# A change to a kernel

A Trainium2 kernel in raw Bass. Each change is traced through the code before it is run; then its result is given, and at the end why.

## The inputs

From the reference program:

~~~python
kernel_name = 'mk_flamingo_gated_d2_seqx_r4_41f237'
~~~

The reference program's inputs, by name, type and shape:

~~~text
x: float32 [2, 1024, 256]
ctx_1024: float32 [2, 77, 256]
fside_BxSxS2_0: float32 [2, 1024, 77]
g_xattn: float32 [2]
g_ffn: float32 [2]
L0_xattn_w_q: float32 [256, 256]
L0_xattn_w_k: float32 [256, 256]
L0_xattn_w_v: float32 [256, 256]
L0_xattn_w_o: float32 [256, 256]
L0_ffn_w1: float32 [1024, 256]
L0_ffn_w2: float32 [256, 1024]
L1_xattn_Wq: float32 [256, 256]
L1_xattn_bq: float32 [256]
L1_xattn_Wk: float32 [256, 256]
L1_xattn_bk: float32 [256]
L1_xattn_Wv: float32 [256, 256]
L1_xattn_bv: float32 [256]
L1_xattn_Wo: float32 [256, 256]
L1_xattn_bo: float32 [256]
L1_xattn_distance_scaling: float32 []
L1_ffn_router_w: float32 [8, 256]
L1_ffn_router_b: float32 [8]
L1_ffn_w1: float32 [8, 256, 1024]
L1_ffn_b1: float32 [8, 1024]
L1_ffn_w2: float32 [8, 1024, 256]
L1_ffn_b2: float32 [8, 256]
L1_ffn_gamma: float32 [256]
L1_ffn_beta: float32 [256]
~~~

## The kernel

This version passes the check below. Parts that the changes do not touch are left out, as marked.

~~~python
import numpy as np
from contextlib import ExitStack
import concourse.bass as bass
from concourse import mybir
F32, F16 = mybir.dt.float32, mybir.dt.float16
ALU = mybir.AluOpType
ACT = mybir.ActivationFunctionType
AX = mybir.AxisListType
B, S, D, H, KEYS, HID = 2, 1024, 256, 16, 77, 1024
HD = D // H
N = B * S
NT = N // 128
UR = 256
NU = N // UR
UPB = NU // B
DK = D // 128
FK = HID // 128
HH = H // 2
TPH = 5
KR = -(-HH * KEYS // TPH)
KC = KR * TPH
VW = HD + 1
VH0 = [t * KR // KEYS for t in range(TPH)]
VHN = [min(HH, ((t + 1) * KR - 1) // KEYS + 1) - VH0[t] for t in range(TPH)]
SLOTS = max(VHN)
M0 = 128 - 2 * H
SX = 16.0
SW = 16.0
SY = SX * SW
SK = 16.0
SSC = SY * SK / HD ** -0.5
SM = 1024.0
SV = 64.0
SONE = SV / SX
SHIFT = 8.0
MAGIC = 1.5 * 2.0 ** 23
EPS = 1e-5
def build(nc, io):
    es = ExitStack()
    with es:
        def sb(name, shape, dt=F32):
            return es.enter_context(nc.sbuf_tensor(name, shape, dt))
        def sem(name):
            return es.enter_context(nc.semaphore(name))
# ... lines 45 to 54 left out
        wraw = {}
# ... lines 56 to 77 left out
        NSC = 5
# ... lines 79 to 91 left out
        v32 = sb("v32", [KEYS, B, D])
# ... lines 93 to 113 left out
        hq = wspace[:, 0].rearrange("p a b c -> p (a b c)").bitcast(F16).rearrange("p (a j n) -> p a j n", a=2, j=2)
        ham = sb("ham", [128, 4, 2]); dq2 = sb("dq2", [128, NT])
        hqT = wspace[:, 1].rearrange("p a b c -> p (a b c)").bitcast(F16).rearrange("p (a j c r) -> p a j c r", a=2, j=2, c=FK)
        eh32 = h32[:, :, :].rearrange("p a (b c r) -> p (a b) c r", b=2, c=2)
        ehT = [t[:, 0:2 * FK * UR].rearrange("p (a c r) -> p a c r", a=2, c=FK) for t in pp]
        y32, xgb = [hq1[:, i, :].rearrange("p (a j d) -> p a j d", a=2, j=2) for i in (0, 1)]
        ps = [es.enter_context(nc.psum_tensor(f"ps{i}", [128, 512], F32)) for i in range(2)]
        psD2 = es.enter_context(nc.psum_tensor("psD", [128, 2, 512], F32))
        psBE = es.enter_context(nc.psum_tensor("psBE", [128, 2, 512], F32))
        psT = [es.enter_context(nc.psum_tensor(f"psT{i}", [128, 512], F32)) for i in range(2)]
        psQ, psG = ps
        psD = [psD2[:, i, :] for i in range(2)]
        def hps(n):
            return (psD2, psBE)[n % 2][:, :, :].rearrange("p b c -> p (b c)")
        def hTps(j):
            return (psT[0], psQ)[j][:, :].bitcast(F16)[:, 0:FK * 128].rearrange("p (c r) -> p c r", c=FK)
        def xT_bank(u):
            return psT[1] if u < NU - 3 else psT[0]
        def eps_(n):
            return (psD2[:, 0, :], psD2[:, 1, :], psQ, psT[1])[n % 4]
        d_x = [sem(f"d_x{u}") for u in range(NU)]
        d_ctx = sem("d_ctx"); d_row = sem("d_row"); d_col = sem("d_col")
        d_w = {k: sem(f"d_w{k[1]}{k[0]}") for k in wraw}
        d_tw1 = sem("d_tw1"); d_tw2 = sem("d_tw2"); d_ew1 = sem("d_ew1"); d_ew2 = sem("d_ew2")
# ... lines 138 to 151 left out
            def __init__(self, tag, names):
                self.s = {n: sem(f"{n}_{tag}") for n in names.split()}
            def __getitem__(self, n):
                return self.s[n]
        A = [Stage(f"a{l}", "pq pm pmT psc ppv poT pwo pxT qhi qlo mx ms mTc exp phi plo norm oTh oTl res app xn q1 xTh xTl")
             for l in (0, 1)]
        F = Stage("f0", "pm1 phT pm2 pxT gelu amax q1 hq hTc res xn xb xTh xTl")
        E = Stage("f1", "pm1 pm2 relu hlo y xgb xb out")
        L0 = Stage("l0", "xn pxT xTh xTl")
        C_ONES, C_ID, C_HMASK, C_SEL, C_VM, C_MIND, C_ID16, C_IDM = range(1, 9)
        def ge(eng, s, n):
            if n > 0:
                eng.wait_ge(s, n)
        def parts(tile, u):
            return [t[:, :, u * UR:(u + 1) * UR] for t in tile]
# ... lines 167 to 196 left out
        def _(pool):
            def link(i):
                n_pool[0] += 1
                i.then_inc(c_pool, 1)
                pool.wait_ge(c_pool, n_pool[0])
            def diag(t, v):
                link(nc.gpsimd.memset(t[:, :], 0.0))
                nc.gpsimd.affine_select(out=t[:, :], in_=t[:, :], compare_op=ALU.not_equal, fill=v, base=0,
                                        pattern=[[-1, 128]], channel_multiplier=1).then_inc(s_const, 1)
            def keys_low(l):
                pool.wait_ge(s_ks, l + 1)
                for c in range(DK):
                    for b in range(B):
                        i = nc.gpsimd.tensor_tensor(
                            kt[l][1][:, c, b, 0:HH * KEYS].rearrange("p (h k) -> p h k", h=HH),
                            ksp[1][:, c:c + 1, b * KEYS:(b + 1) * KEYS].to_broadcast([128, HH, KEYS]),
                            hmask[:, :].unsqueeze(2).to_broadcast([128, HH, KEYS]), ALU.mult)
                i.then_inc(s_ktl, 1)
            def rsqrt(n):
                pool.wait_ge(s_var, n + 1)
                nc.gpsimd.tensor_tensor(lns[:, n % 4, 1, :], lns[:, n % 4, 0, :], mhalf[:, :], ALU.pow).then_inc(s_rs, 1)
            nc.gpsimd.memset(epsc[:, 1:2], 1e-9)
            nc.gpsimd.memset(epsc[:, 3:4], MAGIC)
            def normalise(n, out, u, scale):
                rsqrt(n)
                g = lns[:, n % 4, :, :]
                pool.wait_ge(s_rs, n + 1)
                link(nc.gpsimd.tensor_tensor(g[:, 2, :], g[:, 1, :], g[:, 1, :], ALU.mult))
                link(nc.gpsimd.tensor_tensor(g[:, 3, :], g[:, 0, :], g[:, 2, :], ALU.mult))
                link(nc.gpsimd.tensor_scalar(g[:, 4, :], g[:, 3, :], -0.5 * scale, 1.5 * scale, ALU.mult, ALU.add))
                link(nc.gpsimd.tensor_tensor(g[:, 5, :], g[:, 4, :], g[:, 1, :], ALU.mult))
                link(nc.gpsimd.tensor_tensor(out, xs[:, 2 * u:2 * u + 2, :],
                                             mv[:, n % 4, :, 0:1].to_broadcast([128, 2, D]), ALU.subtract))
                return nc.gpsimd.tensor_tensor(out, out, g[:, 5, :].unsqueeze(2).to_broadcast([128, 2, D]), ALU.mult)
# ... lines 231 to 277 left out
            def plo_unit(l, u):
                a = A[l]
                for r in range(5):
                    n = 5 * u + r
                    pool.wait_ge(a["phi"], n + 1)
                    ge(pool, a["ppv"], 2 * (u - 1))
                    nc.gpsimd.tensor_tensor(pl[:, u % 2, 2 * r:2 * r + 2, :], p32[:, n % 4, :, :],
                                            ph[:, u % 2, 2 * r:2 * r + 2, :], ALU.subtract).then_inc(a["plo"], 1)
# ... lines 286 to 296 left out
                    ge(pool, A[0]["xn"], 2 * u - 2)
                    normalise(NU + u, xn[:, u % 2, :, :], u, 1.0).then_inc(A[0]["app"], 1)
            pool.wait_ge(s_gsc, 3)
            for u in range(NU):
                if u == 0:
                    pool.wait_ge(A[0]["xn"], 2 * NU)
                if u == 2:
                    pool.wait_ge(A[0]["psc"], 5 * NU)
                    keys_low(1)
                ge(pool, F["pxT"], u - 1)
                normalise(2 * NU + u, xn[:, u % 2, :, :], u, SX).then_inc(F["xn"], 1)
                nc.gpsimd.tensor_tensor(xs[:, 2 * u:2 * u + 2, :], xs[:, 2 * u:2 * u + 2, :],
                                        orow[:, 0:1, :].to_broadcast([128, 2, D]), ALU.add).then_inc(F["xb"], 1)
# ... lines 310 to 327 left out
        def _(act):
# ... lines 329 to 334 left out
            act.dma_start(b1_c[:, :], io["b1"]).then_inc(d_col, 16)
            act.dma_start(bv_r[:, :], io["bv"]).then_inc(d_col, 16)
            def tables_kv(l):
                act.wait_ge(s_kp, l + 1)
                ge(act, s_ks, l)
                for c in range(DK):
                    src = psD[0][:, c * 256:c * 256 + B * KEYS]
                    if l == 0:
                        i = a_(k32[:, c, :], src, ACT.Copy, scale=SK)
                    else:
                        i = a_(k32[:, c, :], src, ACT.Identity, scale=SK, bias=bks[:, c:c + 1])
                i.then_inc(s_k32, 1)
                act.wait_ge(s_vp, l + 1)
                ge(act, s_v, l)
                a_(v32[:, :, :], psD[1][0:KEYS, :].rearrange("p (b d) -> p b d", b=B), ACT.Copy, scale=SV).then_inc(s_v32, 1)
            def xT_hi(stage, u, bank=psT[1]):
                act.wait_ge(stage["pxT"], u + 1)
                a_(xT[0][:, :, u * UR:(u + 1) * UR], bank[:, :].rearrange("p (c r) -> p c r", c=DK),
                   ACT.Copy).then_inc(stage["xTh"], 1)
            act.wait_ge(s_const, C_ONES)
            a_(epsc[:, 0:1], epsc[:, 1:2], ACT.Copy)
            tables_kv(0)
            for u in (0, 1):
                w = "qo"[u]
                act.wait_ge(d_w[0, w], 16)
                a_(whl[0, w][0][:, :, :], wraw[0, w][:, :, :], ACT.Copy, scale=SW).then_inc(s_sph, 1)
                xT_hi(L0, u, psT[u])
            act.wait_ge(d_row, 16 * 7)
            a_(gate[:, :], bc[:, 0:4], ACT.Tanh).then_inc(s_gate, 1)
            def setup(s, r):
                if s < 3 and r == (2 if s == 0 else 4):
                    xT_hi(L0, 2 * s + 2, psT[0])
                if s == 0 and r in (0, 2):
                    k = r // 2
                    raw, w, d = ((tw1_raw, tw1, d_tw1), (tw2_raw, tw2, d_tw2))[k]
                    act.wait_ge(d, 16)
                    a_(w[:, :, :], raw[:, :, :], ACT.Abs, accum_out=wsum[:, k:k + 1]).then_inc(s_abs, 1)
                if s in (3, 4) and r in (1, 2, 4, 5):
                    i = {1: 0, 2: 1, 4: 2, 5: 3}[r]
# ... lines 374 to 377 left out
                    raw = tw_raw[:, k, i * 512:(i + 1) * 512]
                    a_(raw, raw, ACT.Identity, scale=wrs[:, k:k + 1], bias=epsc[:, 3:4]).then_inc(s_tr, 1)
                t = slice(r // 3 * NT // 2, (r // 3 + 1) * NT // 2)
                c = slice(r // 3 * N // 2, (r // 3 + 1) * N // 2)
# ... lines 382 to 385 left out
                if s == 6 and r in (1, 4):
                    act.wait_ge(s_bm, 1)
                    a_(bT[0][:, c], distT[:, c], ACT.Copy, scale=dcol[0:KEYS, 0:1]).then_inc(s_bt, 1)
                if s in (4, 5) and r == 3:
                    w = "qo"[s - 4]
                    act.wait_ge(d_w[1, w], 16)
                    a_(whl[1, w][0][:, :, :], wraw[1, w][:, :, :], ACT.Copy, scale=SW).then_inc(s_sph, 1)
            def expert_weights(s, r):
                raw, w, d = ((ew1_raw, ew1, d_ew1), (ew2_raw, ew2, d_ew2))[s - 2]
                if r == 1:
                    act.wait_ge(d, 16)
                n = w[0].shape[1] // 2
                i = r // 3
                a_(w[0][:, i * n:(i + 1) * n, :], raw[:, i * n:(i + 1) * n, :], ACT.Copy, scale=SW).then_inc(s_sph, 1)
            def attn_slot(l, s):
                a = A[l]
                u = s - 1
                if 0 <= u < NU:
                    act.wait_ge(a["pmT"], u + 1)
                    ge(act, a["psc"], 5 * (u - 1))
                    o = mT[M0:, u % 2, :] if l == 0 else bmT[M0:, u * UR:(u + 1) * UR]
                    a_(o, psT[1][0:2 * H, 0:UR // 2].bitcast(F16), ACT.Copy).then_inc(a["mTc"], 1)
                u = s
                if u < NU:
                    act.wait_ge(a["pq"], u + 1)
                    ge(act, a["psc"], 5 * (u - 1))
                    for c in range(DK):
                        if l == 0:
                            i = a_(q[0][:, u % 2, c, :], psQ[:, c * UR:(c + 1) * UR], ACT.Copy)
                        else:
                            i = a_(q[0][:, u % 2, c, :], psQ[:, c * UR:(c + 1) * UR], ACT.Identity, bias=bqs[:, c:c + 1])
                    i.then_inc(a["qhi"], 1)
                for r in range(6):
                    if l == 0:
                        setup(s, r)
                    if l == 1 and s in (2, 3) and r in (1, 4):
                        expert_weights(s, r)
                    u = s - 1
                    n = 5 * u + r
                    if r < 5 and 0 <= u < NU:
                        act.wait_ge(a["psc"], n + 1)
                        ge(act, a["plo"], n - 3)
                        a_(p32[:, n % 4, :, :], psD[n % 2][0:KR, :].rearrange("p (t r) -> p t r", t=2),
                           ACT.Exp, scale=1.0 / SSC).then_inc(a["exp"], 1)
                    if r > 0 and 0 <= u < NU:
                        n -= 1
                        act.wait_ge(a["exp"], n + 1)
                        ge(act, a["ppv"], 2 * (u - 1))
                        a_(ph[:, u % 2, 2 * r - 2:2 * r, :], p32[:, n % 4, :, :], ACT.Copy).then_inc(a["phi"], 1)
                    u = s - 3
                    if r == 2 and 0 <= u < NU:
                        act.wait_ge(a["poT"], u + 1)
                        ge(act, a["pwo"], u - 1)
                        a_(oT[0][:, u % 2, :, :], psT[0][:, :].rearrange("p (c r) -> p c r", c=DK),
                           ACT.Copy).then_inc(a["oTh"], 1)
                    u = s - 5
                    if r == 1 and l == 0 and 0 <= u < NU:
                        act.wait_ge(a["xn"], 2 * u + 1)
                        for j in (0, 1):
                            i = a_(xn[:, u % 2, j, :], xn[:, u % 2, j, :], ACT.Identity, scale=am[:, 2, j:j + 1],
                                   bias=epsc[:, 3:4])
                        i.then_inc(a["q1"], 1)
                u = s - 5
                if 0 <= u < NU:
                    if l == 0:
                        act.wait_ge(a["pxT"], u + 1)
                        a_(xT[0][:, :, u * UR:(u + 1) * UR],
                           psT[0][:, 0:256].bitcast(F16).rearrange("p (c r) -> p c r", c=DK),
                           ACT.Copy).then_inc(a["xTh"], 1)
                    else:
                        xT_hi(a, u, psT[0])
            def ternary_first(s):
                f = F
                u = s
                if u < NU:
                    for j in (0, 1):
                        n = 2 * u + j
                        act.wait_ge(f["pm1"], n + 1)
                        if u > 0:
                            act.wait_ge(f["amax"], u)
                            act.wait_ge(f["q1"], 2 * u)
                        a_(h32[:, j, :], hps(n), ACT.Gelu, scale=dq1[:, n:n + 1]).then_inc(f["gelu"], 1)
                u = s - 1
                if 0 <= u < NU:
                    for j in (0, 1):
                        act.wait_ge(f["phT"], 2 * u + j + 1)
                        ge(act, f["pm2"], u - 1)
                        a_(hqT[:, u % 2, j, :, :], hTps(j), ACT.Copy).then_inc(f["hTc"], 1)
            def ternary_second(s):
                f = F
                u = s
                if u < NU:
                    for j in (0, 1):
                        n = 2 * u + j
                        act.wait_ge(f["amax"], u + 1)
                        ge(act, f["hq"], n - 1)
                        a_(hq1[:, j, :], h32[:, j, :], ACT.Identity, scale=ham[:, 2, j:j + 1], bias=epsc[:, 3:4]).then_inc(f["q1"], 1)
                u = s - 4
                if 0 <= u < NU:
                    xT_hi(f, u, xT_bank(u))
            def ternary_slot(s):
                ternary_first(s)
                ternary_second(s)
# ... lines 489 to 497 left out
                        c = 2 * r + i2
                        i = a_(eh32[:, n % 4, i2, :], eps_(n)[:, i2 * UR:(i2 + 1) * UR], ACT.Relu,
                               scale=1.0 / SW, bias=b1s[:, c:c + 1])
                    i.then_inc(e["relu"], 1)
            def expert_out(u):
                pass
            for s in range(NU + 2):
                attn_slot(0, s)
                if s < 3:
                    xT_hi(L0, 2 * s + 3, psT[0])
                if s == 0:
                    act.wait_ge(d_dist, 32)
                    a_(distN[:, :, :], distN[:, :, :], ACT.Ln, bias=epsc[:, 1:2]).then_inc(s_ln, 1)
                    a_(distT[:, :], distT[:, :], ACT.Ln, bias=epsc[0:KEYS, 1:2]).then_inc(s_ln, 1)
                if s == NU:
                    tables_kv(1)
            for s in (0, 1, 2):
                ternary_first(s)
                attn_slot(0, NU + 2 + s)
                ternary_second(s)
            for s in range(3, NU + 1):
                ternary_slot(s)
            attn_slot(1, 0)
            ternary_slot(NU + 1)
            attn_slot(1, 1)
            ternary_slot(NU + 2)
            attn_slot(1, 2)
# ... lines 525 to 541 left out
        def _(dve):
            v = nc.vector
            def link(i):
                n_dve[0] += 1
                i.then_inc(c_dve, 1)
                dve.wait_ge(c_dve, n_dve[0])
            def stats(n, src, eps=EPS):
                for j in (0, 1):
                    i = v.bn_stats(st[:, n % 4, j, :], src[:, j, :])
                link(i)
                for j in (0, 1):
                    i = v.bn_aggr(mv[:, n % 4, j, :], st[:, n % 4, j, :])
                link(i)
                v.tensor_scalar(lns[:, n % 4, 0, :], mv[:, n % 4, :, 1], eps, None, ALU.add).then_inc(s_var, 1)
            def refine(n, scale):
                g = lns[:, n % 4, :, :]
                dve.wait_ge(s_rs, n + 1)
                link(v.tensor_tensor(g[:, 2, :], g[:, 1, :], g[:, 1, :], ALU.mult))
                link(v.tensor_tensor(g[:, 3, :], g[:, 0, :], g[:, 2, :], ALU.mult))
                link(v.tensor_scalar(g[:, 4, :], g[:, 3, :], -0.5 * scale, 1.5 * scale, ALU.mult, ALU.add))
                link(v.tensor_tensor(g[:, 5, :], g[:, 4, :], g[:, 1, :], ALU.mult))
                return g[:, 5, :]
            def apply(n, out, src, r):
                for j in (0, 1):
                    i = v.tensor_scalar(out[:, j, :], src[:, j, :], mv[:, n % 4, j, 0:1], r[:, j:j + 1],
                                        ALU.subtract, ALU.mult)
                return i
            def xT_lo(stage, u, bank=psT[1]):
                dve.wait_ge(stage["xTh"], u + 1)
                v.tensor_tensor(xT[1][:, :, u * UR:(u + 1) * UR], bank[:, :].rearrange("p (c r) -> p c r", c=DK),
                                xT[0][:, :, u * UR:(u + 1) * UR], ALU.subtract).then_inc(stage["xTl"], 1)
            def split_keys(l):
                dve.wait_ge(s_k32, l + 1)
                ge(dve, s_ktl, l)
                link(v.tensor_copy(ksp[0][:, :, :], k32[:, :, :]))
                v.tensor_tensor(ksp[1][:, :, :], k32[:, :, :], ksp[0][:, :, :], ALU.subtract).then_inc(s_ks, 1)
            def keys_high(l, i):
                c, b = divmod(i, B)
                if l == 1 and i == 0:
                    dve.wait_ge(A[0]["psc"], 5 * NU)
                v.tensor_tensor(kt[l][0][:, c, b, 0:HH * KEYS].rearrange("p (h k) -> p h k", h=HH),
                                ksp[0][:, c:c + 1, b * KEYS:(b + 1) * KEYS].to_broadcast([128, HH, KEYS]),
                                hmask[:, :].unsqueeze(2).to_broadcast([128, HH, KEYS]), ALU.mult).then_inc(s_kt, 1)
            def tables_v(l, step):
                if step == 0:
                    dve.wait_ge(s_v32, l + 1)
                    ge(dve, s_vop, 4 * l)
                    link(v.tensor_copy(vsp[0][:, :, 0:D], v32[:, :, :]))
                    v.tensor_tensor(vsp[1][:, :, 0:D], v32[:, :, :], vsp[0][:, :, 0:D], ALU.subtract).then_inc(s_v, 1)
                    return
                b, hf = divmod(step - 1, 2)
                dve.wait_ge(s_vop, 4 * l + step)
                for p in (0, 1):
                    src = psG[0:KR, p * 240:(p + 1) * 240].rearrange("p (t s d) -> p t s d", t=TPH, s=SLOTS)
                    i = v.tensor_tensor((vo, vlo)[p][l][:, b, hf, :, :, 0:HD], src,
                                        vm[:, :, :].unsqueeze(3).to_broadcast([KR, TPH, SLOTS, HD]), ALU.mult)
                i.then_inc(s_vo, 1)
                v.tensor_scalar(vo[l][:, b, hf, :, :, HD], vm[:, :, :], SM * SONE, None, ALU.mult).then_inc(s_vo, 1)
            def ln0_stats(u):
                dve.wait_ge(d_x[u], 16)
                stats(u, xs[:, 2 * u:2 * u + 2, :])
            def ln0_apply(u, r):
                ge(dve, L0["pxT"], u - 1)
                apply(u, xn[:, u % 2, :, :], xs[:, 2 * u:2 * u + 2, :], r).then_inc(L0["xn"], 1)
            def split_low(k, raw, hl):
                dve.wait_ge(s_sph, k)
                v.scalar_tensor_tensor(hl[1][:, :, :], raw[:, :, :], SW, hl[0][:, :, :],
                                       ALU.mult, ALU.subtract).then_inc(s_spl, 1)
# ... lines 610 to 623 left out
            def ln0_steps(s, r):
                u = 2 * s + 2 + r // 3
                if r % 3 == 2 and u + 2 < NU:
                    ln0_stats(u + 2)
                if r == (3 if s == 0 else 5):
                    xT_lo(L0, 2 * s + 2, psT[0])
# ... lines 630 to 647 left out
            def ternary_scales():
                dve.wait_ge(s_wsp, 1)
                link(v.tensor_scalar(ws[:, :], psG[:, 0:2], 1.0 / (D * HID), EPS, ALU.mult, ALU.max))
                v.tensor_scalar(ws127[:, :], ws[:, :], 1.0 / 127.0, None, ALU.mult)
                v.reciprocal(wrs[:, :], ws[:, :]).then_inc(s_ws, 1)
            def ternary_round(k, i):
                raw, w = [t[:, :, :].rearrange("p c n -> p (c n)")[:, i * 512:(i + 1) * 512]
                          for t in ((tw1_raw, tw1), (tw2_raw, tw2))[k]]
                dve.wait_ge(s_tr, 4 * k + i + 1)
                link(v.tensor_scalar(raw, raw, MAGIC, 1.0, ALU.subtract, ALU.min))
                v.tensor_scalar(w, raw, -1.0, None, ALU.max).then_inc(s_tw, 1)
            def bias_low(i):
                c = slice(i * N // 2, (i + 1) * N // 2)
                dve.wait_ge(s_bt, i + 1)
                v.scalar_tensor_tensor(bT[1][:, c], distT[:, c], dcol[0:KEYS, 0:1], bT[0][:, c], ALU.mult,
                                       ALU.subtract).then_inc(s_bias, 1)
            def expert_weights_low(k, i):
                raw, w = ((ew1_raw, ew1), (ew2_raw, ew2))[k]
                c = slice(i * w[0].shape[1] // 2, (i + 1) * w[0].shape[1] // 2)
                dve.wait_ge(s_sph, 4 + 2 * k + i + 1)
                v.scalar_tensor_tensor(w[1][:, c, :], raw[:, c, :], SW, w[0][:, c, :], ALU.mult,
                                       ALU.subtract).then_inc(s_spl, 1)
# ... lines 670 to 683 left out
            def later_stages(l, s):
                if l == 0 and 4 <= s < 8:
                    for i in (0, 1):
                        ternary_round(*divmod(2 * (s - 4) + i, 4))
                if l == 0 and s in (5, 6):
                    split_low(s - 2, wraw[1, "qo"[s - 5]], whl[1, "qo"[s - 5]])
                if l == 0 and s in (7, 8):
                    bias_low(s - 7)
                if l == 1 and 3 <= s < 7:
                    expert_weights_low(*divmod(s - 3, 2))
            def attn_slot(l, s, guess0):
                a = A[l]
                u = s
                if u < NU:
                    dve.wait_ge(a["qhi"], u + 1)
                    for c in range(DK):
                        if l == 0:
                            i = v.tensor_tensor(q[1][:, u % 2, c, :], psQ[:, c * UR:(c + 1) * UR], q[0][:, u % 2, c, :], ALU.subtract)
                        else:
                            i = v.scalar_tensor_tensor(q[1][:, u % 2, c, :], psQ[:, c * UR:(c + 1) * UR], bqs[:, c:c + 1],
                                                       q[0][:, u % 2, c, :], ALU.add, ALU.subtract)
                    i.then_inc(a["qlo"], 1)
                for r in range(6):
                    j, k = divmod(r, 3)
# ... lines 708 to 762 left out
            def ternary_first(s):
                f = F
                u = s
                if u < NU:
                    g = ham
                    for j in (0, 1):
                        n = 2 * u + j
                        dve.wait_ge(f["gelu"], n + 1)
                        i = v.tensor_reduce(g[:, 0, j:j + 1], h32[:, j, :], AX.X, ALU.max, apply_absolute_value=True)
                    link(i)
                    link(v.tensor_scalar(g[:, 1, :], g[:, 0, :], EPS, None, ALU.max))
                    link(v.reciprocal(g[:, 3, :], g[:, 1, :]))
                    ge(dve, f["q1"], 2 * u)
                    v.tensor_scalar(dq2[:, 2 * u:2 * u + 2], g[:, 1, :], ws127[:, 1:2], gate[:, 2:3], ALU.mult, ALU.mult)
                    v.tensor_scalar(g[:, 2, :], g[:, 3, :], 127.0, None, ALU.mult).then_inc(f["amax"], 1)
            def ternary_second(s):
                f = F
                u = s
                if u < NU:
                    for j in (0, 1):
                        n = 2 * u + j
                        dve.wait_ge(f["q1"], n + 1)
                        ge(dve, f["phT"], n - 3)
                        v.tensor_scalar(hq[:, u % 2, j, :], hq1[:, j, :], MAGIC, None, ALU.subtract).then_inc(f["hq"], 1)
                u = s - 2
                if 0 <= u < NU:
                    x_u = xs[:, 2 * u:2 * u + 2, :]
                    dve.wait_ge(f["pm2"], u + 1)
                    for j in (0, 1):
                        n = 2 * u + j
                        i = v.scalar_tensor_tensor(x_u[:, j, :], psG[:, j * D:(j + 1) * D], dq2[:, n:n + 1],
                                                   x_u[:, j, :], ALU.mult, ALU.add)
                    i.then_inc(f["res"], 1)
                    dve.wait_ge(f["res"], u + 1)
                    stats(2 * NU + u, x_u)
                u = s - 4
                if 0 <= u < NU:
                    xT_lo(f, u, xT_bank(u))
            def ternary_slot(s):
                ternary_first(s)
                ternary_second(s)
            def expert_hidden(u):
                e = E
                dve.wait_ge(A[1]["ppv"], min(2 * (NU - 1 + u), 2 * NU))
                for r in range(4):
                    n = 4 * u + r
                    dve.wait_ge(e["relu"], n + 1)
                    ge(dve, e["pm2"], u - 1)
                    link(v.tensor_copy(ehT[0][:, u % 2, 2 * r:2 * r + 2, :], eh32[:, n % 4, :, :]))
                    v.tensor_tensor(ehT[1][:, u % 2, 2 * r:2 * r + 2, :], eh32[:, n % 4, :, :],
                                    ehT[0][:, u % 2, 2 * r:2 * r + 2, :], ALU.subtract).then_inc(e["hlo"], 1)
            def expert_out(u):
                e = E
                n = 4 * NU + u
                y = y32[:, u % 2, :, :]
                dve.wait_ge(e["pm2"], u + 1)
                dve.wait_ge(e["xb"], u + 1)
                ge(dve, d_out[u % 2], 16 * (u // 2))
                v.scalar_tensor_tensor(y, xnk[:, 2 * u:2 * u + 2, :], SY / SX, psG[:, :].rearrange("p (j d) -> p j d", j=2),
                                       ALU.mult, ALU.add).then_inc(e["y"], 1)
                dve.wait_ge(e["y"], u + 1)
                stats(n, y, EPS * SY * SY)
                r = refine(n, 1.0)
                link(apply(n, y, y, r))
                link(v.tensor_tensor(y, y, gg[:, :].unsqueeze(1).to_broadcast([128, 2, D]), ALU.mult))
                dve.wait_ge(e["xgb"], u + 1)
                v.tensor_tensor(y, y, xgb[:, u % 2, :, :], ALU.add).then_inc(e["out"], 1)
            for s in range(NU + 2):
                attn_slot(0, s, NU)
                if s < 3:
                    xT_lo(L0, 2 * s + 3, psT[0])
                if s == 0:
                    split_low(2, wraw[0, "o"], whl[0, "o"])
                    tables_v(0, 0)
                if s == 2:
                    ternary_scales()
            for s in (0, 1, 2):
                ternary_first(s)
                attn_slot(0, NU + 2 + s, NU)
                ternary_second(s)
            for s in range(3, NU + 1):
                ternary_slot(s)
                if s == 3:
                    split_keys(1)
                if 4 <= s < 8:
                    keys_high(1, s - 4)
                if s == 7:
                    tables_v(1, 0)
            attn_slot(1, 0, 3 * NU)
            ternary_slot(NU + 1)
            attn_slot(1, 1, 3 * NU)
            ternary_slot(NU + 2)
# ... lines 855 to 872 left out
        def _(pe):
            mm, tr = nc.tensor.matmul, nc.tensor.transpose
            def x_transposes(src, done, bank=psT[1]):
                for j in (0, 1):
                    for c in range(DK):
                        i = tr(bank[:, c * UR + j * 128:c * UR + j * 128 + 128], src[:, j, c * 128:(c + 1) * 128], id32[:, :])
                i.then_inc(done, 1)
            def tables_kv(l):
                pe.wait_ge(d_ctx, 16)
                pe.wait_ge(d_w[l, "k"], 16)
                if l == 1:
                    pe.wait_ge(A[0]["exp"], 5 * NU)
                for c in range(DK):
                    for k in range(DK):
                        i = mm(psD[0][:, c * 256:c * 256 + B * KEYS], wraw[l, "k"][:, k, c * 128:(c + 1) * 128],
                               ctxT[:, k, :], start=(c == 0 and k == 0), stop=(c == k == DK - 1))
                i.then_inc(s_kp, 1)
                pe.wait_ge(d_w[l, "v"], 16)
                if l == 1:
                    pe.wait_ge(d_col, 16 * 4)
                for b in range(B):
                    o = psD[1][0:KEYS, b * D:(b + 1) * D]
                    for k in range(DK):
                        i = mm(o, ctxT[:, k, b * KEYS:(b + 1) * KEYS], wraw[l, "v"][:, k, :],
                               start=(b == 0 and k == 0), stop=(b == 1 and k == DK - 1 and l == 0))
                    if l == 1:
                        i = mm(o, ones32[0:1, 0:KEYS], bv_r[:, :], start=False, stop=(b == 1))
                i.then_inc(s_vp, 1)
# ... lines 901 to 910 left out
                        h0 = hf * HH + VH0[t]
                        i = mm(psG[0:KR, p * 240 + t * 48:p * 240 + t * 48 + 48], sel[:, t * KR:(t + 1) * KR],
                               vsp[p][:, b, h0 * HD:(h0 + SLOTS) * HD], start=(p == 0 and t == 0), stop=(p == 1 and t == TPH - 1))
                i.then_inc(s_vop, 1)
            def ln0_transposes(u):
                pe.wait_ge(L0["xn"], u + 1)
                if u > 1:
                    pe.wait_ge(L0["xTh"], u)
                    pe.wait_ge(L0["xTl"], u)
                x_transposes(xn[:, u % 2, :, :], L0["pxT"], psT[1] if u == 1 else psT[0])
            tables_kv(0)
            pe.wait_ge(s_const, C_ID)
            ln0_transposes(0)
            ln0_transposes(1)
            def scores(l, u, r):
                a, b = A[l], u // UPB
                if r == 0:
                    pe.wait_ge(a["qhi"], u + 1)
                    pe.wait_ge(a["qlo"], u + 1)
                    pe.wait_ge(a["mTc"], u + 1)
                    if u == 0:
                        pe.wait_ge(s_v32, l + 1)
                        pe.wait_ge(s_ktl, l + 1)
                n = 5 * u + r
                ge(pe, a["exp"], n - 1)
                for k in (0, 1):
                    hf, t = divmod(2 * r + k, TPH)
                    o = psD[n % 2][0:KR, k * UR:(k + 1) * UR]
# ... lines 939 to 970 left out
            def values(l, u):
# ... lines 972 to 975 left out
                pe.wait_ge(a["plo"], 5 * u + 5)
                pe.wait_ge(a["mx"], min(6 * (u + 3), 6 * NU))
                for j in (0, 1):
                    rows_ = slice(j * 128, (j + 1) * 128)
# ... lines 980 to 1007 left out
            def queries(l, u):
                a = A[l]
                ge(pe, a["qhi"], u)
                ge(pe, a["qlo"], u)
                xh, xl = parts(xT, u)
                w = whl[l, "q"]
                for c in range(DK):
                    for k in range(DK):
                        for x_, w_ in ((xh, 0), (xl, 0), (xh, 1)):
                            i = mm(psQ[:, c * UR:(c + 1) * UR], w[w_][:, k, c * 128:(c + 1) * 128], x_[:, k, :],
                                   start=(c == 0 and k == 0 and x_ is xh and w_ == 0), stop=(c == k == DK - 1 and w_ == 1))
                i.then_inc(a["pq"], 1)
            def input_transposed(l, u):
# ... lines 1021 to 1024 left out
                ge(pe, a["oTl"], min(s - 2, NU))
                pe.wait_ge(a["xn"], (2 if l == 0 else 1) * (u + 1))
                ge(pe, a["xTh"], u)
                if l == 1:
                    ge(pe, a["xTl"], u)
                if l == 0:
                    ge(pe, F["hTc"], 2 * (s - NU - 2) - 1)
                    for j in (0, 1):
                        for c in range(DK):
                            i = tr(psT[0][:, (c * UR + j * 128) // 2:(c * UR + j * 128) // 2 + 64].bitcast(F16),
                                   xq[:, u % 2, j, c * 128:(c + 1) * 128], id16[:, :])
                    i.then_inc(a["pxT"], 1)
                else:
                    x_transposes(xnk[:, 2 * u:2 * u + 2, :], a["pxT"], psT[0])
            def outputs_transposed(l, u):
                a = A[l]
                if not 0 <= u < NU:
                    return
                if u == 0:
                    pe.wait_ge((L0, F)[l]["xTl"], NU)
                pe.wait_ge(a["norm"], 2 * u + 2)
                ge(pe, a["xTh"], u - 2)
                if l == 1:
                    ge(pe, a["xTl"], u - 2)
                ge(pe, a["oTh"], u)
                ge(pe, a["oTl"], u)
                for j in (0, 1):
                    for c in range(DK):
# ... lines 1053 to 1055 left out
            def attn_slot(l, s):
                    a = A[l]
                    u = s - 1
                    if 0 <= u < NU:
                        pe.wait_ge(a["ms"], u + 1)
                        ge(pe, a["mTc"], u)
                        if l == 1 and u == 0:
                            pe.wait_ge(F["xTl"], NU - 3)
                        if l == 0 and u == 0:
                            pe.wait_ge(s_const, C_ID16)
                            pe.wait_ge(L0["xTl"], 2)
                        for j in (0, 1):
                            i = tr(psT[1][0:2 * H, j * 64:(j + 1) * 64].bitcast(F16), mhl[:, u % 2, j, :], id16[:, :])
                        i.then_inc(a["pmT"], 1)
                    if s < NU:
                        before(l, s)
                        queries(l, s)
                    for r in range(6):
                        if r < 5 and 0 <= s - 1 < NU:
                            scores(l, s - 1, r)
                        if s < NU:
                            maxima(l, s, r)
                        if r == 1:
                            outputs_transposed(l, s - 3)
                        if s == 1 and 1 <= r < 5:
                            tables_vo(l, r - 1)
                        if l == 0 and s < 3 and r == (1 if s == 0 else 3):
                            ln0_transposes(2 * s + 2)
                    if 0 <= s - 3 < NU:
                        if s == 3 and l == 0:
                            pe.wait_ge(s_spl, 2)
                            pe.wait_ge(s_ws, 1)
                        project(l, s - 3)
                    input_transposed(l, s - 5)
                    if 0 <= s - 2 < NU:
                        values(l, s - 2)
                    if l == 0 and s < 3:
                        ln0_transposes(2 * s + 3)
            def before(l, u):
                pe.wait_ge((L0, F)[l]["xTl"], u + 1)
                if u == 0:
                    pe.wait_ge(s_spl, (1, 4)[l])
                    if l == 1:
                        pe.wait_ge(s_const, C_IDM)
                        pe.wait_ge(s_bias, 2)
                        pe.wait_ge(F["hTc"], 2 * NU)
                        pe.wait_ge(F["gelu"], 2 * NU)
                if u == 2 and l == 0:
                    pe.wait_ge(s_abs, 2)
                    pe.wait_ge(s_vo, 8)
                    mm(psG[:, 0:2], ones32[:, :], wsum[:, :], start=True, stop=True).then_inc(s_wsp, 1)
            def ternary_first(s):
                f = F
                if s == 0:
                    pe.wait_ge(s_tw, 8)
                    pe.wait_ge(A[0]["norm"], 2 * NU)
                    pe.wait_ge(s_k32, 2)
                    pe.wait_ge(s_v32, 2)
                if s == 2:
                    pe.wait_ge(A[0]["res"], NU)
                u = s
                if u < NU:
                    for j in (0, 1):
                        n = 2 * u + j
                        pe.wait_ge(A[0]["xTh"], u + 1)
                        ge(pe, f["gelu"], n - 1)
                        for c in (0, 1):
                            for k in range(DK):
                                i = mm(hps(n)[:, c * 512:(c + 1) * 512], xT[0][:, k, n * 128:(n + 1) * 128],
                                       tw1[:, k, c * 512:(c + 1) * 512], start=(k == 0), stop=(k == DK - 1))
                        i.then_inc(f["pm1"], 1)
                u = s - 1
                if 0 <= u < NU:
                    for j in (0, 1):
                        n = 2 * u + j
                        pe.wait_ge(f["hq"], n + 1)
                        pe.wait_ge(A[0]["xTh"], min(u + 6, NU))
                        ge(pe, f["hTc"], 2 * u - 1 + j)
                        for c in range(FK):
                            i = tr(hTps(j)[:, c, :], hq[:, u % 2, j, c * 128:(c + 1) * 128], id16[:, :])
                        i.then_inc(f["phT"], 1)
            def ternary_second(s):
                f = F
                u = s - 2
                if 0 <= u < NU:
                    pe.wait_ge(f["hTc"], 2 * u + 2)
                    ge(pe, f["res"], u)
                    for j in (0, 1):
                        for c in range(FK):
                            i = mm(psG[:, j * D:(j + 1) * D], hqT[:, u % 2, j, c, :], tw2[:, c, :],
                                   start=(j == 0 and c == 0), stop=(j == 1 and c == FK - 1))
                    i.then_inc(f["pm2"], 1)
                u = s - 4
                if 0 <= u < NU:
                    pe.wait_ge(f["xn"], u + 1)
                    if u == NU - 3:
                        pe.wait_ge(f["hTc"], 2 * NU)
                    ge(pe, f["xTh"], u)
                    ge(pe, f["xTl"], u)
                    x_transposes(xn[:, u % 2, :, :], f["pxT"], xT_bank(u))
            def ternary_slot(s):
                ternary_first(s)
                ternary_second(s)
            def expert_hidden(u):
                e = E
                if u == 0:
                    pe.wait_ge(s_spl, 8)
                    pe.wait_ge(A[1]["qlo"], NU)
                    pe.wait_ge(A[1]["mTc"], NU)
                pe.wait_ge(A[1]["xTl"], u + 1)
                xh, xl = parts(xT, u)
                for r in range(4):
                    n = 4 * u + r
                    ge(pe, e["relu"], n - 3)
                    if n < 2:
                        pe.wait_ge(A[1]["exp"], 5 * NU)
                    for i2 in (0, 1):
                        c = slice((2 * r + i2) * 128, (2 * r + i2 + 1) * 128)
# ... lines 1174 to 1179 left out
            def expert_out(u):
                e = E
                if u == 0:
                    pe.wait_ge(A[1]["res"], NU)
                pe.wait_ge(e["hlo"], 4 * u + 4)
                ge(pe, e["y"], u)
                for j in (0, 1):
                    o = psG[:, j * D:(j + 1) * D]
                    for c in range(FK):
                        for x_, w_ in ((0, 0), (0, 1), (1, 0)):
                            i = mm(o, ehT[x_][:, u % 2, c, j * 128:(j + 1) * 128], ew2[w_][:, c, :],
                                   start=(j == 0 and c == 0 and x_ == 0 and w_ == 0),
                                   stop=(j == 1 and c == FK - 1 and x_ == 1))
                i.then_inc(e["pm2"], 1)
            for s in range(NU + 2):
                attn_slot(0, s)
                if s == NU:
                    tables_kv(1)
            for s in (0, 1, 2):
                ternary_first(s)
                attn_slot(0, NU + 2 + s)
                ternary_second(s)
            for s in range(3, NU + 1):
                ternary_slot(s)
            attn_slot(1, 0)
            ternary_slot(NU + 1)
            attn_slot(1, 1)
            ternary_slot(NU + 2)
            attn_slot(1, 2)
# ... lines 1209 to 1224 left out
_OUT = ((B, S, D), "float32")
def kernel(**inputs):
# ... lines 1227 to 1247 left out
    io = {k: nc.dram_tensor(f"in_{k}", v.shape, mybir.dt.from_np(v.dtype), kind="ExternalInput").ap()
          for k, v in arrays.items()}
    io["out"] = nc.dram_tensor("out_0", (N, D), F32, kind="ExternalOutput").ap()
# ... lines 1251 to 1254 left out
~~~

## The check

Each version is built for the chip and then run in the instruction-level simulator with its race detector on. The run must end, and the outputs must be finite and agree with the reference within bounds. A version can fail by a data race, a semaphore race, a deadlock, NaN or inf, wrong values, a read of memory that it has not written, or a refusal by the build. The simulator fills memory that was never written with NaN and refuses most reads of bytes that still belong to an earlier tile.

## Change 1, to the kernel above

~~~diff
--- before.py
+++ after.py
@@ -117,18 +117,18 @@
         eh32 = h32[:, :, :].rearrange("p a (b c r) -> p (a b) c r", b=2, c=2)
         ehT = [t[:, 0:2 * FK * UR].rearrange("p (a c r) -> p a c r", a=2, c=FK) for t in pp]
         y32, xgb = [hq1[:, i, :].rearrange("p (a j d) -> p a j d", a=2, j=2) for i in (0, 1)]
-        ps = [es.enter_context(nc.psum_tensor(f"ps{i}", [128, 512], F32)) for i in range(2)]
-        psD2 = es.enter_context(nc.psum_tensor("psD", [128, 2, 512], F32))
-        psBE = es.enter_context(nc.psum_tensor("psBE", [128, 2, 512], F32))
-        psT = [es.enter_context(nc.psum_tensor(f"psT{i}", [128, 512], F32)) for i in range(2)]
-        psQ, psG = ps
+        def psum(name, banks):
+            return es.enter_context(nc.psum_tensor(name, [128, banks, 512], F32))
+        psD2, psBE, psR, psS = psum("psD", 2), psum("psBE", 2), psum("psR", 2), psum("psS", 2)
         psD = [psD2[:, i, :] for i in range(2)]
+        psQ, psG = psR[:, 0, :], psS[:, 0, :]
+        psT = [psS[:, 1, :], psR[:, 1, :]]
         def hps(n):
-            return (psD2, psBE)[n % 2][:, :, :].rearrange("p b c -> p (b c)")
+            return (psD2, psR)[n % 2][:, :, :].rearrange("p b c -> p (b c)")
         def hTps(j):
-            return (psT[0], psQ)[j][:, :].bitcast(F16)[:, 0:FK * 128].rearrange("p (c r) -> p c r", c=FK)
+            return (psT[0], psBE[:, 0, :])[j][:, :].bitcast(F16)[:, 0:FK * 128].rearrange("p (c r) -> p c r", c=FK)
         def xT_bank(u):
-            return psT[1] if u < NU - 3 else psT[0]
+            return psBE[:, 1, :] if u < NU - 3 else psT[0]
         def eps_(n):
             return (psD2[:, 0, :], psD2[:, 1, :], psQ, psT[1])[n % 4]
         d_x = [sem(f"d_x{u}") for u in range(NU)]
@@ -300,7 +300,7 @@
             for u in range(NU):
                 if u == 0:
                     pool.wait_ge(A[0]["xn"], 2 * NU)
-                if u == 2:
+                if u == 3:
                     pool.wait_ge(A[0]["psc"], 5 * NU)
                     keys_low(1)
                 ge(pool, F["pxT"], u - 1)
@@ -338,7 +338,7 @@
                 act.wait_ge(s_kp, l + 1)
                 ge(act, s_ks, l)
                 for c in range(DK):
-                    src = psD[0][:, c * 256:c * 256 + B * KEYS]
+                    src = psQ[:, c * 256:c * 256 + B * KEYS]
                     if l == 0:
                         i = a_(k32[:, c, :], src, ACT.Copy, scale=SK)
                     else:
@@ -346,7 +346,7 @@
                 i.then_inc(s_k32, 1)
                 act.wait_ge(s_vp, l + 1)
                 ge(act, s_v, l)
-                a_(v32[:, :, :], psD[1][0:KEYS, :].rearrange("p (b d) -> p b d", b=B), ACT.Copy, scale=SV).then_inc(s_v32, 1)
+                a_(v32[:, :, :], psT[1][0:KEYS, :].rearrange("p (b d) -> p b d", b=B), ACT.Copy, scale=SV).then_inc(s_v32, 1)
             def xT_hi(stage, u, bank=psT[1]):
                 act.wait_ge(stage["pxT"], u + 1)
                 a_(xT[0][:, :, u * UR:(u + 1) * UR], bank[:, :].rearrange("p (c r) -> p c r", c=DK),
@@ -456,6 +456,8 @@
                         xT_hi(a, u, psT[0])
             def ternary_first(s):
                 f = F
+                if s == 0:
+                    act.wait_ge(s_bias, 2)
                 u = s
                 if u < NU:
                     for j in (0, 1):
@@ -501,7 +503,7 @@
                     i.then_inc(e["relu"], 1)
             def expert_out(u):
                 pass
-            for s in range(NU + 2):
+            for s in range(NU + 1):
                 attn_slot(0, s)
                 if s < 3:
                     xT_hi(L0, 2 * s + 3, psT[0])
@@ -511,11 +513,11 @@
                     a_(distT[:, :], distT[:, :], ACT.Ln, bias=epsc[0:KEYS, 1:2]).then_inc(s_ln, 1)
                 if s == NU:
                     tables_kv(1)
-            for s in (0, 1, 2):
+            for s in range(4):
                 ternary_first(s)
-                attn_slot(0, NU + 2 + s)
+                attn_slot(0, NU + 1 + s)
                 ternary_second(s)
-            for s in range(3, NU + 1):
+            for s in range(4, NU + 1):
                 ternary_slot(s)
             attn_slot(1, 0)
             ternary_slot(NU + 1)
@@ -687,8 +689,8 @@
                         ternary_round(*divmod(2 * (s - 4) + i, 4))
                 if l == 0 and s in (5, 6):
                     split_low(s - 2, wraw[1, "qo"[s - 5]], whl[1, "qo"[s - 5]])
-                if l == 0 and s in (7, 8):
-                    bias_low(s - 7)
+                if l == 0 and s in (6, 7):
+                    bias_low(s - 6)
                 if l == 1 and 3 <= s < 7:
                     expert_weights_low(*divmod(s - 3, 2))
             def attn_slot(l, s, guess0):
@@ -827,7 +829,7 @@
                 link(v.tensor_tensor(y, y, gg[:, :].unsqueeze(1).to_broadcast([128, 2, D]), ALU.mult))
                 dve.wait_ge(e["xgb"], u + 1)
                 v.tensor_tensor(y, y, xgb[:, u % 2, :, :], ALU.add).then_inc(e["out"], 1)
-            for s in range(NU + 2):
+            for s in range(NU + 1):
                 attn_slot(0, s, NU)
                 if s < 3:
                     xT_lo(L0, 2 * s + 3, psT[0])
@@ -836,16 +838,16 @@
                     tables_v(0, 0)
                 if s == 2:
                     ternary_scales()
-            for s in (0, 1, 2):
+            for s in range(4):
                 ternary_first(s)
-                attn_slot(0, NU + 2 + s, NU)
+                attn_slot(0, NU + 1 + s, NU)
                 ternary_second(s)
-            for s in range(3, NU + 1):
+            for s in range(4, NU + 1):
                 ternary_slot(s)
-                if s == 3:
+                if s == 4:
                     split_keys(1)
-                if 4 <= s < 8:
-                    keys_high(1, s - 4)
+                if 5 <= s < 9:
+                    keys_high(1, s - 5)
                 if s == 7:
                     tables_v(1, 0)
             attn_slot(1, 0, 3 * NU)
@@ -881,17 +883,18 @@
                 pe.wait_ge(d_ctx, 16)
                 pe.wait_ge(d_w[l, "k"], 16)
                 if l == 1:
-                    pe.wait_ge(A[0]["exp"], 5 * NU)
+                    pe.wait_ge(A[0]["qlo"], NU)
+                    pe.wait_ge(A[0]["mTc"], NU)
                 for c in range(DK):
                     for k in range(DK):
-                        i = mm(psD[0][:, c * 256:c * 256 + B * KEYS], wraw[l, "k"][:, k, c * 128:(c + 1) * 128],
+                        i = mm(psQ[:, c * 256:c * 256 + B * KEYS], wraw[l, "k"][:, k, c * 128:(c + 1) * 128],
                                ctxT[:, k, :], start=(c == 0 and k == 0), stop=(c == k == DK - 1))
                 i.then_inc(s_kp, 1)
                 pe.wait_ge(d_w[l, "v"], 16)
                 if l == 1:
                     pe.wait_ge(d_col, 16 * 4)
                 for b in range(B):
-                    o = psD[1][0:KEYS, b * D:(b + 1) * D]
+                    o = psT[1][0:KEYS, b * D:(b + 1) * D]
                     for k in range(DK):
                         i = mm(o, ctxT[:, k, b * KEYS:(b + 1) * KEYS], wraw[l, "v"][:, k, :],
                                start=(b == 0 and k == 0), stop=(b == 1 and k == DK - 1 and l == 0))
@@ -914,6 +917,8 @@
                 i.then_inc(s_vop, 1)
             def ln0_transposes(u):
                 pe.wait_ge(L0["xn"], u + 1)
+                if u == 1:
+                    pe.wait_ge(s_v32, 1)
                 if u > 1:
                     pe.wait_ge(L0["xTh"], u)
                     pe.wait_ge(L0["xTl"], u)
@@ -929,7 +934,8 @@
                     pe.wait_ge(a["qlo"], u + 1)
                     pe.wait_ge(a["mTc"], u + 1)
                     if u == 0:
-                        pe.wait_ge(s_v32, l + 1)
+                        if l == 1:
+                            pe.wait_ge(F["gelu"], 2 * NU)
                         pe.wait_ge(s_ktl, l + 1)
                 n = 5 * u + r
                 ge(pe, a["exp"], n - 1)
@@ -1028,7 +1034,7 @@
                 if l == 1:
                     ge(pe, a["xTl"], u)
                 if l == 0:
-                    ge(pe, F["hTc"], 2 * (s - NU - 2) - 1)
+                    ge(pe, F["hTc"], 2 * (s - NU - 1) - 1)
                     for j in (0, 1):
                         for c in range(DK):
                             i = tr(psT[0][:, (c * UR + j * 128) // 2:(c * UR + j * 128) // 2 + 64].bitcast(F16),
@@ -1043,6 +1049,8 @@
                 if u == 0:
                     pe.wait_ge((L0, F)[l]["xTl"], NU)
                 pe.wait_ge(a["norm"], 2 * u + 2)
+                if l == 0:
+                    ge(pe, F["hTc"], 2 * (u - NU + 2) - 1)
                 ge(pe, a["xTh"], u - 2)
                 if l == 1:
                     ge(pe, a["xTl"], u - 2)
@@ -1059,8 +1067,6 @@
                     if 0 <= u < NU:
                         pe.wait_ge(a["ms"], u + 1)
                         ge(pe, a["mTc"], u)
-                        if l == 1 and u == 0:
-                            pe.wait_ge(F["xTl"], NU - 3)
                         if l == 0 and u == 0:
                             pe.wait_ge(s_const, C_ID16)
                             pe.wait_ge(L0["xTl"], 2)
@@ -1095,10 +1101,13 @@
                 pe.wait_ge((L0, F)[l]["xTl"], u + 1)
                 if u == 0:
                     pe.wait_ge(s_spl, (1, 4)[l])
+                    if l == 0:
+                        pe.wait_ge(s_k32, 1)
                     if l == 1:
                         pe.wait_ge(s_const, C_IDM)
                         pe.wait_ge(s_bias, 2)
                         pe.wait_ge(F["hTc"], 2 * NU)
+                        pe.wait_ge(F["xTl"], NU - 3)
                         pe.wait_ge(F["gelu"], 2 * NU)
                 if u == 2 and l == 0:
                     pe.wait_ge(s_abs, 2)
@@ -1108,9 +1117,12 @@
                 f = F
                 if s == 0:
                     pe.wait_ge(s_tw, 8)
-                    pe.wait_ge(A[0]["norm"], 2 * NU)
+                    pe.wait_ge(A[0]["exp"], 5 * NU)
+                    pe.wait_ge(A[0]["mTc"], NU)
                     pe.wait_ge(s_k32, 2)
                     pe.wait_ge(s_v32, 2)
+                if s == 1:
+                    pe.wait_ge(A[0]["norm"], 2 * NU)
                 if s == 2:
                     pe.wait_ge(A[0]["res"], NU)
                 u = s
@@ -1129,7 +1141,7 @@
                     for j in (0, 1):
                         n = 2 * u + j
                         pe.wait_ge(f["hq"], n + 1)
-                        pe.wait_ge(A[0]["xTh"], min(u + 6, NU))
+                        pe.wait_ge(A[0]["xTh"], min(u + 5, NU))
                         ge(pe, f["hTc"], 2 * u - 1 + j)
                         for c in range(FK):
                             i = tr(hTps(j)[:, c, :], hq[:, u % 2, j, c * 128:(c + 1) * 128], id16[:, :])
@@ -1191,15 +1203,15 @@
                                    start=(j == 0 and c == 0 and x_ == 0 and w_ == 0),
                                    stop=(j == 1 and c == FK - 1 and x_ == 1))
                 i.then_inc(e["pm2"], 1)
-            for s in range(NU + 2):
+            for s in range(NU + 1):
                 attn_slot(0, s)
                 if s == NU:
                     tables_kv(1)
-            for s in (0, 1, 2):
+            for s in range(4):
                 ternary_first(s)
-                attn_slot(0, NU + 2 + s)
+                attn_slot(0, NU + 1 + s)
                 ternary_second(s)
-            for s in range(3, NU + 1):
+            for s in range(4, NU + 1):
                 ternary_slot(s)
             attn_slot(1, 0)
             ternary_slot(NU + 1)
~~~

### Trace

1. Inventory of the diff, in order.
 - PSUM declarations: four two-bank tensors. psR holds psQ and psT[1]; psS holds psG and psT[0]. `hps` odd moves to psR, `hTps(1)` to psBE bank 0, `xT_bank` for u<5 to psBE bank 1.
 - Pool: `keys_low(1)` moves to u==3.
 - ACT: `tables_kv` sources are psQ/psT[1]; a wait on `s_bias`; loops re-cut (main range(9), then four interleaved slots 9..12).
 - DVE: `bias_low` at s 6,7; same re-cut; `split_keys(1)` at 4; `keys_high` at 5..8.
 - PE: `tables_kv` targets and waits; `ln0_transposes(1)` waits `s_v32`; `scores` waits `gelu`; hTc formulas; `before` waits; `ternary_first` waits; `min(u+5, NU)`; the re-cut.

2. Sizes. NU = 2048/256 = 8. The old banks are 1+1+2+2+2 = 8; the new are 2·4 = 8, or 16 KiB per partition, exactly the PSUM. `psBE[:, 0, :]` is [128,512] fp32, 1024 fp16 after the bitcast, and FK*128 = 1024. `psR[:, :, :]` rearranges into 1024 contiguous floats. Every matmul still stays within 512 columns and one bank. Legal.

3. Layer-0 tables. `tables_kv(0)` now fills psQ and psT[1]. psQ is next written by `queries(0, 0)`; `before` adds `pe.wait_ge(s_k32, 1)`. psT[1] is next written by `ln0_transposes(1)`, which adds `pe.wait_ge(s_v32, 1)`. ACT produces both in `tables_kv(0)`, before its `xT_hi`, so no cycle. `start` is set once per bank, so the second column group meets clear bits and overwrites, as the Trainium skill's PSUM page describes. psD was untouched, so dropping `s_v32` from `scores` loses nothing at l=0.

4. Layer-1 tables, after PE slot 8. psQ's readers end with qlo 8; psT[1]'s end with mTc 8, from ACT at the start of slot 8. Both are waited on. ACT reads the result after its slot 8, and `s_ks`/`s_v` need only 1. Closed.

5. First ternary trip, s=0, now before slot 9. n=0 writes psD: `exp` ≥ 40 frees it. n=1 writes psR: k32 2, v32 2 and mTc 8 free psQ and psT[1]. `tw` 8 is produced in DVE slots 4..7. Do slots 9..12 touch psR? `queries` needs s<8 and the `mhl` transpose needs s-1<8, so the printed code does not.

6. Norm wait, now at s=1. `values(0,7)` is in PE slot 9, before `ternary_first(1)`. The DVE norm code is left out. In the passing order DVE did slots up to 9, then waited on gelu, which needed norm 16; hence norm 16 is reached by slot 9. The new DVE order puts slot 9 before `ternary_first(1)`. No cycle, and psBE bank 0 is free before `hTps(1)`.

7. psT[0] alternation. At s=1 phT waits xTh min(0+5,8)=5; ACT slot 9 handles u=4, giving 5. At s=3 (u=2) it wants 7; slot 11 gives 7. At s=4 it wants 8; slot 12 gives 8. Output transposes: u=6 in slot 9 gives -1, no wait, and no phT exists yet. u=7 in slot 10 gives 1, matching phT 1 at s=1. Input transposes: slot 10 →1, 11 →3, 12 →5; ACT's ternary_first(1), (2), (3) reach 2, 4, 6 before the matching slot. Closed in both directions.

8. Does `A[0]["res"]` ≥ 8 at PE s=2 still come in time? PE projects u=7 in slot 10. DVE now finishes only slots up to 10 before `ternary_first(2)` waits for gelu 5. If the residual of u ran in DVE slot u+4, that would be slot 11 and a cycle; in slot u+3 it is done. The deciding DVE lines are left out. Step 6 and `ternary_second` both show DVE consuming a PE result in the same slot, which fits u+3. Nothing printed shows the cycle; this remains a residual risk.

9. `s_var` counts. Ternary stats 16 now follow slot 11. Attention stats 15 must precede them; that code is left out, but `input_transposed` consumes xn for u=s-5, and earlier stats at u+4 or u+3 fit. No violation is shown.

10. psBE bank 1. F transposes u=0..4 run at s=4..8, with xTh/xTl waits between them. u=5 goes to psT[0] at s=9 and waits hTc 16; A0 xTh 8 was met at phT. Both ACT and DVE use `xT_bank`. Then `before(1,0)` waits hTc 16, F xTl 5 and gelu 16. xTl 5 comes from DVE s=8, ahead of its attn_slot(1,0), so psBE, psQ and psT[1] are free. That covers the removed wait before the `mhl` transpose, which runs one slot later. `scores` at l=1 waits gelu 16, which frees psD.

11. Keys. DVE runs `split_keys(1)` after slot 4. Pool at u=3 waits s_ks 2, having produced xn 3; DVE slot 4 needs only xn 1. PE needs xn 4 at s=7, later than s_ks. `keys_high` runs at s=5,6,7,8, i=0..3: all four pieces, before DVE attn_slot(1,0). The layer-1 consumer wait on s_kt is left out.

12. Bias. DVE `bias_low(0)` at slot 6 waits s_bt 1, from ACT slot 6, r=1. Reaching it needs pmT 6, pq 7 and psc 26, all resting on earlier DVE slots. The s_bm producer is left out. `bias_low(1)` at slot 7 waits s_bt 2, from ACT slot 6, r=4. ACT's new `s_bias` 2 wait before the first Gelu orders h32 writes behind those reads, and DVE reaches it in slot 7. No cycle.

13. Early h32 write: does it overlap p32, still read by Pool's plo? The declarations are left out, and exp 40 alone would not order plo. No printed line shows such an alias. hq writes follow amax and q1 on DVE, after the split_low reads; the PE's table reads are behind k32 2 and v32 2.

14. Weighing. No certain fault emerges. The riskiest new access is `hps(1)` on psR while attention 0 is unfinished; `pe.wait_ge(A[0]["mTc"], NU)` with `s_k32` and `s_v32` closes it. The remaining risk is a deadlock over `res`, then an unseen alias. The forecast is a pass.

Verdict before the run: it passes the check (chance of passing: 75 in 100).

### Result

The version passed the check.

## Why change 1 passed

A near version failed with a data race:

~~~text
PsumBankConflict: PSUM bank conflict (core 0): Activation READ(psR) and the earlier PE WRITE(psR) both use PSUM bank 4, partitions 0-31, and nothing orders them: the earlier instruction is PE instruction #1125 and engine Activation is only synchronized with PE instructions through #1113.
Prior Instruction I-5047 :  PE Matmult out=[dt.float32@psR_set:[[1024, 128], [1, 512]]] in=[dt.float16@tw1_set+1024:[[2048, 128], [1, 512]], dt.float16@xT_hi_set+2176:[[4096, 128], [1, 128]]] start_tensor_calc=False stop_tensor_calc=True tile_size=(128, 128) tile_position=(0, 0) 
[cut]
~~~

From that version to this one:

~~~diff
--- before.py
+++ after.py
@@ -1120,8 +1120,8 @@
                     pe.wait_ge(A[0]["exp"], 5 * NU)
                     pe.wait_ge(A[0]["mTc"], NU)
+                    pe.wait_ge(s_k32, 2)
+                    pe.wait_ge(s_v32, 2)
                 if s == 1:
                     pe.wait_ge(A[0]["norm"], 2 * NU)
-                    pe.wait_ge(s_k32, 2)
-                    pe.wait_ge(s_v32, 2)
                 if s == 2:
                     pe.wait_ge(A[0]["res"], NU)
~~~

The place easiest to break is the first ternary trip. `hps` now maps odd n to psR, whose two banks are psQ and psT[1]. `tables_kv(1)` fills those same banks just before, and ACT still has to read them into `k32` and `v32`. Under `if s == 0`, `pe.wait_ge(s_k32, 2)` and `pe.wait_ge(s_v32, 2)` hold PE until both reads are done. `mTc` 8 comes from ACT slot 8, before ACT's `tables_kv(1)`, and does not cover these reads.

The near version had these two waits under `if s == 1`, after `ternary_first(0)` had already written psR. Its message fits. The printed matmul writes bank 4, the first bank of psR if banks follow declaration order. Its operand offsets are 1024 in `tw1` (k=1, c=0) and 2176 = 2048 + 128 in `xT_hi` (k=1, n=1). That is the n=1 product of s=0. The Activation read is cut, but the printed code leaves only the `k32` copy of psQ: the `v32` copy reads the other bank, and the Gelu of n=1 waits for `pm1` 2, which follows this matmul.

The rule in the message is that two engines using one bank and the same quadrant need an order. The Trainium skill's PSUM page states the same per bank and quadrant. Behaviour on a chip was not run.

The sharing of psT[0] in the new order is kept by `min(u + 5, NU)` on `xTh`, by the re-based `hTc` count before the input transposes and by the new `hTc` wait in `outputs_transposed`.

The trace in hindsight. Step 5 decided it: it named psR at n=1 and the `k32`/`v32` waits, and step 14 ranked that access as the riskiest. The near run confirms this is the access that fails without them. Steps 6, 8, 9, 11, 12 and 13 rested partly on left-out lines. The pass settles for the simulator that `res` reaches 8 without a cycle, that the `s_var` order holds, and that no `p32` or `h32` alias races in that run. Step 8's residual slot u+3 was a guess that the result fits but does not print.

To carry over. When a PSUM region is remapped onto banks that a setup product used, check that the waits for that product's readers stand before the first trip that writes the new mapping, not one trip later.
